# Softmax scaling of two query tiles moved from VectorE to GpSimd, with the softmax stages rescheduled and the x chunk loaded in one DMA

A Trainium2 kernel in raw Bass, reviewed for correctness before it was run.

## The reference

~~~python
import numpy as np
import jax
import jax.numpy as jnp
def _softmax(x, axis=-1):
    return jax.nn.softmax(x, axis=axis)
def _gelu(x):
    return jax.nn.gelu(x, approximate=True)
def _silu(x):
    return jax.nn.silu(x)
def _sigmoid(x):
    return jax.nn.sigmoid(x)
def _layernorm(x, axis=-1, eps=1e-5):
    m = jnp.mean(x, axis=axis, keepdims=True)
    v = jnp.var(x, axis=axis, keepdims=True)
    return (x - m) / jnp.sqrt(v + eps)
def _scatter_add(tgt, idx, src, axis=0):
    return tgt.at[idx].add(src)
def _segment_sum(src, seg, n):
    return jax.ops.segment_sum(src, seg, n)
kernel_name = 'mk_conv_preact_d1_conv_nhwc64_5c4015'
def setup_inputs(seed: int = 0):
    np.random.seed(seed)
    _w = jnp.asarray
    def _rec_inputs():
        import jax
        import jax.numpy as jnp
        _gk = jax.random.key(seed)
        x = -0.0004039 + 1 * jax.random.normal(jax.random.fold_in(_gk, 1), (1, 512, 384, 64), jnp.float32)
        return x
    x = _rec_inputs()
    def _L0_conv_setup():
        import jax, jax.numpy as jnp
        import numpy as np
        INF = 1000000000.0
        EPS = 1e-05
        def layer_norm(x, g, b):
            mu = jnp.mean(x, axis=-1, keepdims=True)
            var = jnp.mean(jnp.square(x - mu), axis=-1, keepdims=True)
            return (x - mu) * jax.lax.rsqrt(var + EPS) * g + b
        key = jax.random.key(seed)
        ks = jax.random.split(key, 12)
        B, S, N = (1, 512, 384)
        c_in, c_hid, c_z, H = (64, 32, 128, 8)
        d = c_hid * H
        sc = lambda fan: 1.0 / np.sqrt(fan)
        return {'m': jax.random.normal(ks[0], (B, S, N, c_in), jnp.float32), 'z': jax.random.normal(ks[1], (B, N, N, c_z), jnp.float32), 'mask': jnp.ones((B, N, N), jnp.float32), 'gamma_m': jnp.ones((c_in,), jnp.float32), 'beta_m': jnp.zeros((c_in,), jnp.float32), 'gamma_z': jnp.ones((c_z,), jnp.float32), 'beta_z': jnp.zeros((c_z,), jnp.float32), 'w_z': jax.random.normal(ks[2], (c_z, H), jnp.float32) * sc(c_z), 'b_z': jnp.zeros((H,), jnp.float32), 'w_v': jax.random.normal(ks[3], (c_in, d), jnp.float32) * sc(c_in), 'b_v': jnp.zeros((d,), jnp.float32), 'w_g': jax.random.normal(ks[4], (c_in, d), jnp.float32) * sc(c_in), 'b_g': jnp.zeros((d,), jnp.float32), 'w_o': jax.random.normal(ks[5], (d, c_in), jnp.float32) * sc(d), 'b_o': jnp.zeros((c_in,), jnp.float32)}
    _L0_conv_all = _L0_conv_setup()
    _L0_conv_in = {k: v for k, v in _L0_conv_all.items() if k in ('z', 'mask', 'gamma_m', 'beta_m', 'gamma_z', 'beta_z', 'w_z', 'b_z', 'w_v', 'b_v', 'w_g', 'b_g', 'w_o', 'b_o', )}
    del _L0_conv_all
    return {
        "x": x,
        "L0_conv_z": _L0_conv_in["z"],
        "L0_conv_mask": _L0_conv_in["mask"],
        "L0_conv_gamma_m": _L0_conv_in["gamma_m"],
        "L0_conv_beta_m": _L0_conv_in["beta_m"],
        "L0_conv_gamma_z": _L0_conv_in["gamma_z"],
        "L0_conv_beta_z": _L0_conv_in["beta_z"],
        "L0_conv_w_z": _L0_conv_in["w_z"],
        "L0_conv_b_z": _L0_conv_in["b_z"],
        "L0_conv_w_v": _L0_conv_in["w_v"],
        "L0_conv_b_v": _L0_conv_in["b_v"],
        "L0_conv_w_g": _L0_conv_in["w_g"],
        "L0_conv_b_g": _L0_conv_in["b_g"],
        "L0_conv_w_o": _L0_conv_in["w_o"],
        "L0_conv_b_o": _L0_conv_in["b_o"],
    }
def reference(x, L0_conv_z, L0_conv_mask, L0_conv_gamma_m, L0_conv_beta_m, L0_conv_gamma_z, L0_conv_beta_z, L0_conv_w_z, L0_conv_b_z, L0_conv_w_v, L0_conv_b_v, L0_conv_w_g, L0_conv_b_g, L0_conv_w_o, L0_conv_b_o):
    import jax
    import jax.numpy as jnp
    def _L0_conv_ref(m, z, mask, gamma_m, beta_m, gamma_z, beta_z, w_z, b_z, w_v, b_v, w_g, b_g, w_o, b_o):
        import jax, jax.numpy as jnp
        import numpy as np
        INF = 1000000000.0
        EPS = 1e-05
        def layer_norm(x, g, b):
            mu = jnp.mean(x, axis=-1, keepdims=True)
            var = jnp.mean(jnp.square(x - mu), axis=-1, keepdims=True)
            return (x - mu) * jax.lax.rsqrt(var + EPS) * g + b
        B, S, N, c_in = m.shape
        H = w_z.shape[-1]
        C = w_v.shape[-1] // H
        zn = layer_norm(z, gamma_z, beta_z)
        logits = jnp.einsum('bqkz,zh->bhqk', zn, w_z) + b_z[None, :, None, None]
        logits = logits + (INF * (mask - 1.0))[:, None, :, :]
        w = jax.nn.softmax(logits, axis=-1)
        mn = layer_norm(m, gamma_m, beta_m)
        v = (mn @ w_v + b_v).reshape(B, S, N, H, C)
        o = jnp.einsum('bhqk,bskhc->bsqhc', w, v)
        g = jax.nn.sigmoid(mn @ w_g + b_g).reshape(B, S, N, H, C)
        out = (o * g).reshape(B, S, N, H * C) @ w_o + b_o
        return out
    def _gn(v, G=32, eps=1e-5):
        B_, H_, W_, C_ = v.shape
        g = v.reshape(B_, H_, W_, G, C_ // G)
        m = jnp.mean(g, axis=(1, 2, 4), keepdims=True)
        s = jnp.var(g, axis=(1, 2, 4), keepdims=True)
        return ((g - m) / jnp.sqrt(s + eps)).reshape(v.shape)
    def _ln_c(v, eps=1e-6):
        m = jnp.mean(v, axis=-1, keepdims=True)
        s = jnp.var(v, axis=-1, keepdims=True)
        return (v - m) / jnp.sqrt(s + eps)
    def _ln_t(v, eps=1e-5):
        m = jnp.mean(v, axis=-1, keepdims=True)
        s = jnp.var(v, axis=-1, keepdims=True)
        return (v - m) / jnp.sqrt(s + eps)
    def _to_tokens(v):
        B_, H_, W_, C_ = v.shape
        return v.reshape(B_, H_ * W_, C_)
    def _from_tokens(t, like):
        return t.reshape(like.shape)
    x = x + _L0_conv_ref(_gn(x), L0_conv_z, L0_conv_mask, L0_conv_gamma_m, L0_conv_beta_m, L0_conv_gamma_z, L0_conv_beta_z, L0_conv_w_z, L0_conv_b_z, L0_conv_w_v, L0_conv_b_v, L0_conv_w_g, L0_conv_b_g, L0_conv_w_o, L0_conv_b_o)
    return x
_drawn_inputs = setup_inputs
def setup_inputs(seed=0):
    import zlib
    import numpy as np
    out = dict(_drawn_inputs(seed))
    spreads = {'L0_conv_gamma_m': (1.0, 0.6),
     'L0_conv_beta_m': (0.0, 0.1),
     'L0_conv_gamma_z': (1.0, 0.6),
     'L0_conv_beta_z': (0.0, 2.0),
     'L0_conv_b_z': (0.0, 2.0),
     'L0_conv_b_v': (0.0, 0.1),
     'L0_conv_b_g': (0.0, 2.0),
     'L0_conv_b_o': (0.0, 0.1)}
    factors = {}
    for name, (base, spread) in spreads.items():
        noise = np.random.default_rng([zlib.crc32(name.encode()), seed]).standard_normal(out[name].shape)
        drawn = base * np.exp(spread * noise) if base else spread * noise
        out[name] = jnp.asarray(drawn.astype(out[name].dtype))
    for name, factor in factors.items():
        out[name] = (out[name] * factor).astype(out[name].dtype)
    return out
~~~

## The kernel before

This version passed the check below.

Parts that the change does not touch are left out, as marked.

~~~python
from contextlib import ExitStack
import concourse.bass as bass
from concourse import mybir
F32 = mybir.dt.float32
F16 = mybir.dt.float16
I32 = mybir.dt.int32
ALU = mybir.AluOpType
ACT = mybir.ActivationFunctionType
AX_X = mybir.AxisListType.X
ABSMAX = bass.bass_isa.ReduceOp.absmax
P = 128
EPS = 1e-5
INF = 1e9
W_SCALE = 2.0 ** 14
W_TARGET = 2.0 ** 7
R = 8
PAIRS = 12
PERIOD = 2 * PAIRS
FIRST = 24
AHEAD = 12
AFTER = 10
def pair_weighted(nc, x, z, mask, gamma_m, beta_m, gamma_z, beta_z, w_z, b_z, w_v, b_v, w_g, b_g, w_o, b_o, out):
    _, S, N, C = x.shape
    CZ = z.shape[-1]
    H = w_z.shape[-1]
    D = w_v.shape[-1]
    HC = D // H
    T = N // P
    NG = S // R
    STEPS = NG * PAIRS
    LOOPS = (STEPS - 41 - FIRST) // PERIOD
    TAIL = FIRST + LOOPS * PERIOD
    assert (T, C, CZ, H, D) == (3, 64, 128, 8, 256)
    ZB = 16
    ITER = 6
    QT_LOOPS = N // (ZB * ITER)
    NB = T * QT_LOOPS * ITER
    XB = 128
    NX = S * N // P // XB
    PIECES = 4
    GRP = 32
    assert NX == T * QT_LOOPS
    x_rows = x.rearrange("o s (p t) c -> p (o s) (t c)", t=T)
    out_rows = out.rearrange("o s (p t) c -> p (o s) (t c)", t=T)
    x_flat = x.rearrange("o s n c -> (o s n c)").rearrange("(p f) -> p f", p=P)
    z_flat = z.rearrange("o (p t) k c -> p (o t k) c", t=T)
    mask_rows = mask.rearrange("o (p t) k -> p (o t) k", t=T)
    with ExitStack() as ctx:
        def sb(name, shape, dt):
            return ctx.enter_context(nc.sbuf_tensor(name, shape, dt))
        def sem(name):
            return ctx.enter_context(nc.semaphore(name))
# ... lines 53 to 73 left out
        xst3 = reg_a[:, 0:GRP * NX * 6].rearrange("p (g x s) -> p g x s", g=GRP, s=3)
        xch = reg_v[:, 0:XB * C].rearrange("p (n g e) -> p n g e", n=XB, g=GRP)
        ztr = reg_v[:, 8192:12288].rearrange("p (b j n) -> p b j n", b=2, j=4)
        lg = reg_g[:, :].rearrange("p (t h k) -> p t h k", t=T, h=H)
        zst = reg_o[:, 0:3 * N].rearrange("p (k s) -> p k s", s=3)
        zq = reg_o[:, 2304:2304 + 2 * N].rearrange("p (a k) -> p a k", a=2)
        wvg = reg_w[0:C, 0:512]
        wvg_g = reg_w[0:C, 512:1024]
# ... lines 82 to 124 left out
        esum = sb("esum", [P, H], F32)
        einv = sb("einv", [P, H], F32)
        bank = [ctx.enter_context(nc.psum_tensor(f"bank{i}", [P, 512], F32)) for i in range(8)]
        ps_o = bank[0:2]
        ps_v, ps_g, ps_p = bank[2:4], bank[5], bank[6:8]
        ps_lg, ps_back, ps_w = bank[4], bank[5], bank[6:8]
        par_load = sem("par_load")
        mask_load = sem("mask_load")
        z_load = [sem(f"z_load{i}") for i in range(6)]
        xc_load = sem("xc_load")
        xa_load = [sem(f"xa_load{i}") for i in range(2)]
        res_load = [sem(f"res_load{i}") for i in range(2)]
# ... lines 137 to 142 left out
        wmaxa_ready = sem("wmaxa_ready")
        w_ready = sem("w_ready")
        zt_pe = sem("zt_pe")
        zt_sb = sem("zt_sb")
        lg_pe = sem("lg_pe")
        lg_sb = sem("lg_sb")
        bk_pe = sem("bk_pe")
        bk_sb = sem("bk_sb")
        zst_done = sem("zst_done")
        xst_done = sem("xst_done")
        zvar_ready = sem("zvar_ready")
        zstd_ready = sem("zstd_ready")
        soft_in = sem("soft_in")
        soft_exp = sem("soft_exp")
        soft_w = sem("soft_w")
        wt_pe = sem("wt_pe")
        wh_sb = sem("wh_sb")
        wl_sb = sem("wl_sb")
        gn_part = sem("gn_part")
        gn_mm = sem("gn_mm")
        gn_var = sem("gn_var")
        gn_std = sem("gn_std")
        gn_ready = sem("gn_ready")
        ln_shifted = sem("ln_shifted")
        ln_scaled = sem("ln_scaled")
        ln_summed = sem("ln_summed")
# ... lines 169 to 194 left out
        loop_start = [0]
        def passes(eng, body):
            body(0, True)
            loop_start[0] = 1
            with eng.Fori(1, QT_LOOPS) as i:
                body(i, False)
            loop_start[0] = 0
        def steps(eng, step):
            for c in range(-AHEAD, FIRST):
                step(0, c)
            with eng.Fori(0, LOOPS) as it:
                for c in range(FIRST, FIRST + PERIOD):
                    step(it, c)
            for c in range(FIRST, FIRST + STEPS + AFTER - TAIL):
                step(LOOPS, c)
        def exists(it, c, shift):
            return not isinstance(it, int) or 0 <= PERIOD * it + c + shift < STEPS
        def wait(eng, s, it, per, n):
            if isinstance(it, int):
                if per * it + n > 0:
                    eng.wait_ge(s, per * it + n)
            else:
                assert per * loop_start[0] + n > 0
                eng.wait_ge(s, it * per + n)
        @block.sync
        def _(sp):
            sp.dma_start(wvg[:, 0:D], w_v).then_inc(par_load, 16)
            sp.dma_start(wvg[:, D:2 * D], w_g).then_inc(par_load, 16)
            sp.dma_start(bvg[:, 0:D], b_v.rearrange("(a n) -> a n", a=1)).then_inc(par_load, 16)
            sp.dma_start(bvg[:, D:2 * D], b_g.rearrange("(a n) -> a n", a=1)).then_inc(par_load, 16)
            sp.dma_start(wo[:, :, :], w_o.rearrange("(a p) n -> p a n", a=2)).then_inc(par_load, 16)
            sp.dma_start(wz[:, :], w_z).then_inc(par_load, 16)
            sp.dma_start(vec[:, 0:1], gamma_z.rearrange("(p a) -> p a", a=1)).then_inc(par_load, 16)
            sp.dma_start(vec[:, 1:2], beta_z.rearrange("(p a) -> p a", a=1)).then_inc(par_load, 16)
            sp.dma_start(vec[0:C, 2:3], gamma_m.rearrange("(p a) -> p a", a=1)).then_inc(par_load, 16)
            sp.dma_start(vec[0:C, 3:4], beta_m.rearrange("(p a) -> p a", a=1)).then_inc(par_load, 16)
            sp.dma_start(brow[:, 0:H], b_z.rearrange("(a n) -> a n", a=1)).then_inc(par_load, 16)
            sp.dma_start(brow[:, H:H + C], b_o.rearrange("(a n) -> a n", a=1)).then_inc(par_load, 16)
            def at(n, size):
                return n * size if isinstance(n, int) else sp.snap(n * size)
            def load_z(k, slot):
                sp.dma_start(z_buf[slot], z_flat[:, bass.ds(k, ZB), :]).then_inc(z_load[slot], 16)
            def load_chunk(f, part):
                size = XB * C // PIECES
                sp.dma_start(xch.rearrange("p n g e -> p (n g e)")[:, part * size:(part + 1) * size],
                             x_flat[:, bass.ds(f + part * size, size)]).then_inc(xc_load, 16)
            def feed(i, more):
                for b in range(ITER):
                    if b < PIECES:
                        f = at(i, XB * C)
                        if b == 0 and not (isinstance(i, int) and i == 0):
                            taken = at(i, 1)
                            sp.wait_ge(xst_done, taken)
                        load_chunk(f, b)
                    if more:
                        k = at((i + 1) * ITER + b, ZB)
                        turned, measured = at(i * ITER + (b + 1), 4), at(i * ITER + (b + 1), 1)
                        sp.wait_ge(zt_pe, turned)
                        sp.wait_ge(zst_done, measured)
                        load_z(k, b)
            for n in range(ITER):
                load_z(n * ZB, n)
            feed(0, True)
            with sp.Fori(1, T * QT_LOOPS - 1) as i:
                feed(i, True)
            feed(T * QT_LOOPS - 1, False)
            def load_x(row, slot):
                sp.dma_start(xa[:, slot, :, :].rearrange("p (s t) c -> p s (t c)", t=T),
                             x_rows[:, bass.ds(row, R), :]).then_inc(xa_load[slot], 16)
            def load_res(row, slot):
                sp.dma_start(ob[:, slot, :, :, :].rearrange("p s t c -> p s (t c)"),
                             x_rows[:, bass.ds(row, R), :]).then_inc(res_load[slot], 16)
            sp.wait_ge(zt_pe, 4 * NB)
            sp.wait_ge(zst_done, NB)
            load_x(0, 0)
            load_x(R, 1)
            sp.wait_ge(soft_in, 2 * T)
            for m in range(2):
                load_res(m * R, m)
# ... lines 274 to 284 left out
            def count(it, per, n):
                return per * it + n if isinstance(it, int) else sp.snap(it * per + n)
            def step(it, c):
                if c % 2 == 0 and exists(it, c, -1):
                    q = c - 1
                    f, a = q // 4, q % 4 // 2
                    wait(sp, glo_sb, it, PERIOD, q + 1)
                    sp.sem_inc(turn_next, 1)
                    sp.dma_start_transpose(
                        gt[:, f % 3, a, :, :, :].rearrange("p l s n -> p (l s) n"),
                        gh[:, f % 2, a, :, :, :].rearrange("p l s n -> p (l s n)")).then_inc(gt_turn[f % 2][a], 16)
                if c % 12 == 8 and exists(it, c, 16):
                    m = (c + 4) // PAIRS + 1
                    wait(sp, xlo_done, it, 2, m + 1)
# ... lines 299 to 301 left out
                    if exists(it, c, 16 + PERIOD):
                        load_x(count(it, 2 * R, (m + 2) * R), m % 2)
                if c % 12 == 9 and exists(it, c, -21):
                    n = (c - 21) // PAIRS
                    row, ended = count(it, 2 * R, n * R), count(it, 2 * T, T * (n + 1))
                    sp.wait_ge(fin_sb, ended)
                    sp.dma_start(out_rows[:, bass.ds(row, R), :],
                                 ob[:, n % 2, :, :, :].rearrange("p s t c -> p s (t c)"))\
                      .then_inc(out_store[n % 2], 16)
                if c % 12 == 11 and exists(it, c, 1) and exists(it, c, -23):
                    n = (c - 23) // PAIRS
                    row, stored = count(it, 2 * R, (n + 2) * R), count(it, 16, 16 * (n // 2 + 1))
# ... lines 314 to 319 left out
        def _(pool):
# ... lines 321 to 331 left out
                               pattern=[[0, 2], [-1, C]], channel_multiplier=1).then_inc(consts, 1)
            pool.wait_ge(consts, 7)
            for c in (C - 1, 2 * C - 1):
                pool.memset(drop_m[:, c:c + 1], 0.0).then_inc(consts, 1)
                pool.memset(bias_sel[:, c:c + 1], 1.0).then_inc(consts, 1)
            pool.memset(ones_row[:, :], 1.0).then_inc(consts, 1)
            pool.memset(mean_m[:, :], 1.0 / P).then_inc(consts, 1)
            pool.memset(wzc[:, :], 0.0).then_inc(consts, 1)
            pool.memset(eps_c[:, :], EPS).then_inc(consts, 1)
            pool.memset(mhalf[:, :], -0.5).then_inc(consts, 1)
            pool.wait_ge(wmax_ready, 1)
            pool.partition_all_reduce(wmaxa[:, :], wmax[:, :], P, ABSMAX).then_inc(wmaxa_ready, 1)
            for t in range(T):
                if t:
                    pool.wait_ge(soft_in, 2 * t)
                pool.dma_start(mk[:, :], mask_rows[:, t, :]).then_inc(mask_load, 16)
            pool.wait_ge(zt_pe, 4 * NB)
            pool.wait_ge(zst_done, NB)
            for b in range(2):
                pool.memset(xs[:, b, :, :, C - 1:C], 1.0).then_inc(xs_const, 1)
                pool.memset(xs[:, b, :, :, 2 * C - 1:2 * C], 0.0).then_inc(xs_const, 1)
            pool.wait_ge(gn_ready, 2)
            mean_b = gn_mean[:, :].unsqueeze(1).broadcast_to([P, R * T, C])
            rstd_b = gn_rstd[:, :].unsqueeze(1).broadcast_to([P, R * T, C])
            bo_b = bzo[:, H:H + C].unsqueeze(1).broadcast_to([P, R * T, C])
            lnm_b = ln_mean[:, :].unsqueeze(2).broadcast_to([P, R * T, C])
            lnr_b = ln_rstd[:, :].unsqueeze(2).broadcast_to([P, R * T, C])
            def normalise(it, e):
                a = xa[:, e, :, :]
                wait(pool, xa_load[e], it, 16, 16)
                pool.tensor_tensor(a, a, mean_b, op=ALU.subtract).then_inc(ln_shifted, 1)
                wait(pool, ln_shifted, it, 2, e + 1)
                pool.tensor_tensor(a, a, rstd_b, op=ALU.mult).then_inc(ln_scaled, 1)
                wait(pool, ln_mean_ok, it, 2, e + 1)
                pool.tensor_tensor(a, a, lnm_b, op=ALU.subtract).then_inc(ln_centred, 1)
                wait(pool, ln_var_ok, it, 2, e + 1)
                pool.tensor_tensor(ln_rstd[:, :], ln_var[:, :], mhalf[:, :], op=ALU.pow).then_inc(ln_rstd_ok, 1)
                wait(pool, ln_rstd_ok, it, 2, e + 1)
                pool.tensor_tensor(a, a, lnr_b, op=ALU.mult).then_inc(ln_normed, 1)
                wait(pool, xhi_done, it, 2, e + 1)
                lo = xs[:, e, :, :, C:2 * C - 1].rearrange("p t s c -> p s t c")
# ... lines 373 to 375 left out
            def residual(it, e):
                r = ob[:, e, :, :, :].rearrange("p s t c -> p (s t) c")
                wait(pool, res_load[e], it, 16, 16)
                pool.tensor_tensor(r, r, bo_b, op=ALU.add).then_inc(res_ready, 1)
            normalise(0, 0)
            normalise(0, 1)
# ... lines 382 to 390 left out
        def _(act):
            def deviation(t):
                act.wait_ge(zvar_ready, t + 1)
                act.activation(zq[:, 1, :], zq[:, 0, :], ACT.Sqrt).then_inc(zstd_ready, 1)
            def exponentials(t, half):
                act.wait_ge(soft_in, 2 * t + half + 1)
                for h in range(4 * half, 4 * half + 4):
                    act.activation(lg[:, t, h, :], lg[:, t, h, :], ACT.Exp, bias=nmax[:, h:h + 1],
                                   accum_out=esum[:, h:h + 1]).then_inc(soft_exp, 1)
            def weights_hi(t, half):
                for k in range(T):
                    w = (2 * t + half) * T + k
                    act.wait_ge(wt_pe, w + 1)
                    act.activation(wth[:, k, 4 * half:4 * half + 4, t * P:(t + 1) * P],
                                   ps_w[w % 2][:, :].rearrange("p (h q) -> p h q", h=4), ACT.Copy)\
                       .then_inc(wh_sb, 1)
            for t in range(T):
                def turn(i, first, t=t):
                    for b in range(ITER + 1):
                        n = t * QT_LOOPS * ITER + b
                        if b < ITER:
                            wait(act, lg_pe, i, ITER, n - 1)
                            for j in range(4):
                                wait(act, zt_pe, i, 4 * ITER, 4 * n + j + 1)
                                act.activation(ztr[:, b % 2, j, :], bank[j][:, :], ACT.Copy).then_inc(zt_sb, 1)
                        if b:
                            wait(act, lg_pe, i, ITER, n)
                            wait(act, bk_pe, i, ITER, n - 1)
                            act.activation(lraw[:, :], ps_lg[:, :], ACT.Copy).then_inc(lg_sb, 1)
                        if first and t:
                            if b == 0:
                                deviation(t - 1)
                            if b in (2, 3):
                                exponentials(t - 1, b - 2)
                            if b in (4, 5):
                                weights_hi(t - 1, b - 4)
                passes(act, turn)
            def square(m):
                act.activation(sq, xa[:, m % 2, :, :], ACT.Square).then_inc(ln_squared, 1)
            def store_hi(m):
                act.activation(xs[:, m % 2, :, :, 0:C - 1].rearrange("p t s c -> p s t c"),
                               xa[:, m % 2, :, 0:C - 1].rearrange("p (s t) c -> p s t c", t=T), ACT.Copy)\
                   .then_inc(xhi_done, 1)
            act.wait_ge(gn_var, 1)
            act.activation(gn[:, 5, :], gn[:, 4, :], ACT.Sqrt).then_inc(gn_std, 1)
            deviation(T - 1)
            exponentials(T - 1, 0)
            act.wait_ge(ln_centred, 1)
            square(0)
            exponentials(T - 1, 1)
            weights_hi(T - 1, 0)
            act.wait_ge(ln_normed, 1)
            store_hi(0)
            weights_hi(T - 1, 1)
            def step(it, c):
                two = lambda off: (off % PERIOD) // PAIRS
# ... lines 447 to 463 left out
                if exists(it, c, 0):
# ... lines 465 to 468 left out
                    act.activation(gh[:, f % 2, hp // 2, 0, :, hp % 2 * C:(hp % 2 + 1) * C],
                                   gated[:, q % 2, :, :], ACT.Copy).then_inc(ghi_sb, 1)
                m, at = (c + 10) // PAIRS + 1, (c + 10) % PAIRS
                if at == 0 and exists(it, c, 22):
                    wait(act, ln_centred, it, 2, m + 1)
# ... lines 474 to 482 left out
        def _(dve):
            links = [0]
            def link(ins):
                ins.then_inc(dlink, 1)
                links[0] += 1
# ... lines 488 to 492 left out
            dve.tensor_copy(beta_sel[:, 2 * C - 1:2 * C], vec[0:C, 3:4])
            dve.tensor_scalar(wvg_g[:, :], wvg[:, :], vec[0:C, 2:3], None, ALU.mult)
            dve.tensor_scalar(wz_g[:, :], wz[:, :], vec[:, 0:1], None, ALU.mult)
            dve.tensor_scalar(beta_zb[:, :], mean_m[:, :], float(P), vec[:, 1:2], ALU.mult, ALU.mult)\
               .then_inc(prep_w, 1)
            dve.wait_ge(wprod, 1)
            dve.tensor_copy(wzc[:, 0:H], bank[7][:, 0:H])
            dve.tensor_copy(bzo[:, :], bank[7][:, H:2 * H + C])
            link(dve.tensor_copy(wfull[:, :], bank[6][:, :]))
            for i in range(2):
                dve.tensor_reduce(wmax[:, i:i + 1], wfull[:, i * D:(i + 1) * D], axis=AX_X, op=ALU.max,
# ... lines 504 to 506 left out
            dve.wait_ge(wmaxa_ready, 1)
            link(dve.tensor_scalar(wmaxa[:, :], wmaxa[:, :], 1e-30, None, ALU.max))
            link(dve.tensor_scalar(wpow[:, :].bitcast(I32), wmaxa[:, :].bitcast(I32), 0x7F800000, None,
                                   ALU.bitwise_and))
            link(dve.reciprocal(wscale[:, :], wpow[:, :]))
            dve.tensor_scalar(wback[:, :], wpow[:, :], 1.0 / W_TARGET, None, ALU.mult)
            link(dve.tensor_scalar(wscale[:, :], wscale[:, :], W_TARGET, None, ALU.mult))
            dve.tensor_tensor(oscale[:, :], wback[:, 0:1], wback[:, 2:3], op=ALU.mult)
            for i in range(2):
                dve.tensor_scalar(wvg_hi[:, i * D:(i + 1) * D], wfull[:, i * D:(i + 1) * D], wscale[:, i:i + 1],
                                  None, ALU.mult)
            link(dve.tensor_scalar(wo_hi[:, :, :], wo[:, :, :], wscale[:, 2:3], None, ALU.mult))
            for i in range(2):
                dve.scalar_tensor_tensor(wvg_lo[:, i * D:(i + 1) * D], wfull[:, i * D:(i + 1) * D],
                                         wscale[:, i:i + 1], wvg_hi[:, i * D:(i + 1) * D], ALU.mult, ALU.subtract)
            dve.scalar_tensor_tensor(wo_lo[:, :, :], wo[:, :, :], wscale[:, 2:3], wo_hi[:, :, :],
                                     ALU.mult, ALU.subtract).then_inc(w_ready, 1)
            def variance(t):
                dve.wait_ge(zst_done, (t + 1) * QT_LOOPS * ITER)
                dve.tensor_scalar(zq[:, 0, :], zst[:, :, 2], 1.0 / CZ, EPS, ALU.mult, ALU.add)\
                   .then_inc(zvar_ready, 1)
                dve.wait_ge(zvar_ready, t + 1)
            def scale_rows(t):
                dve.wait_ge(mask_load, 16 * (t + 1))
                link(dve.tensor_scalar(mk[:, :], mk[:, :], -1.0, INF, ALU.add, ALU.mult))
                dve.wait_ge(zstd_ready, t + 1)
                link(dve.reciprocal(zq[:, 0, :], zq[:, 1, :]))
            def biased(t, half):
                hs = slice(4 * half, 4 * half + 4)
                dve.wait_ge(bk_sb, (t + 1) * QT_LOOPS * ITER)
                link(dve.tensor_tensor(lg[:, t, hs, :], lg[:, t, hs, :],
                                       zq[:, 0, :].unsqueeze(1).broadcast_to([P, 4, N]), op=ALU.mult))
                for h in range(4 * half, 4 * half + 4):
                    last = dve.scalar_tensor_tensor(lg[:, t, h, :], lg[:, t, h, :], bzo[:, h:h + 1], mk[:, :],
                                                    ALU.add, ALU.add)
                link(last)
                dve.tensor_reduce(nmax[:, hs], lg[:, t, hs, :], axis=AX_X, op=ALU.max, negate=True)\
                   .then_inc(soft_in, 1)
            def normalised(t, half):
                hs = slice(4 * half, 4 * half + 4)
                dve.wait_ge(soft_exp, H * t + 4 * half + 4)
                link(dve.reciprocal(einv[:, hs], esum[:, hs]))
                link(dve.tensor_scalar(einv[:, hs], einv[:, hs], W_SCALE, None, ALU.mult))
                dve.tensor_tensor(lg[:, t, hs, :], lg[:, t, hs, :],
                                  einv[:, hs].unsqueeze(2).broadcast_to([P, 4, N]), op=ALU.mult)\
                   .then_inc(soft_w, 1)
            def weights_lo(t, half):
                for k in range(T):
                    w = (2 * t + half) * T + k
                    dve.wait_ge(wh_sb, w + 1)
                    at = (slice(None), k, slice(4 * half, 4 * half + 4), slice(t * P, (t + 1) * P))
                    dve.tensor_tensor(wtl[at], ps_w[w % 2][:, :].rearrange("p (h q) -> p h q", h=4), wth[at],
                                      op=ALU.subtract).then_inc(wl_sb, 1)
            for t in range(T):
                def measure(i, first, t=t):
                    def keep_logits(b):
                        n = t * QT_LOOPS * ITER + b
                        wait(dve, bk_pe, i, ITER, n + 1)
                        dve.tensor_copy(
                            lg[:, t, :, bass.ds(i * (ITER * ZB) + b * ZB, ZB)]
                            .rearrange("p h (j k) -> p h j k", k=4),
                            ps_back[:, :].rearrange("p (k j h) -> p h j k", k=4, j=4)[:, 0:H, :, :])\
                           .then_inc(bk_sb, 1)
                    for b in range(ITER):
                        if first and t:
                            if b == 0:
                                variance(t - 1)
                            if b == 1:
                                scale_rows(t - 1)
                            if b in (1, 2):
                                biased(t - 1, b - 1)
                            if b in (3, 4):
                                normalised(t - 1, b - 3)
                            if b == 5:
                                weights_lo(t - 1, 0)
                        n = t * QT_LOOPS * ITER + b
                        wait(dve, z_load[b], i, 16, 16 * (n // ITER + 1))
                        for k in range(0, ZB, 2):
                            last = dve.bn_stats(zst[:, bass.ds(i * (ITER * ZB) + (b * ZB + k), 2), :]
                                                .rearrange("p k s -> p (k s)"),
                                                z_buf[b][:, k:k + 2, :].rearrange("p k c -> p c k"))
                        last.then_inc(zst_done, 1)
                        if b >= 2:
                            keep_logits(b - 2)
                    if first and t:
                        weights_lo(t - 1, 1)
                    m = t * QT_LOOPS
                    keep_logits(ITER - 2)
                    wait(dve, xc_load, i, 16 * PIECES, 16 * PIECES * (m + 1))
                    for g in range(GRP):
                        last = dve.bn_stats(xst[:, g, bass.ds(i + m, 1), :].rearrange("p x s -> p (x s)"),
                                            xch[:, :, g, :])
                        if g == GRP // 2:
                            keep_logits(ITER - 1)
                    last.then_inc(xst_done, 1)
                passes(dve, measure)
            cnt = 2 * NX
            dve.wait_ge(xst_done, NX)
            link(dve.tensor_reduce(gn[:, 0, :], xst3[:, :, :, 1], axis=AX_X, op=ALU.add))
            link(dve.tensor_scalar(gn[:, 0, :], gn[:, 0, :], 1.0 / cnt, None, ALU.mult))
            nop = dve.tensor_copy(gn[:, 1, :], gn[:, 0, :])
            nop.then_inc(gn_part, 1)
            link(dve.tensor_tensor(tmp, xst3[:, :, :, 1], gn[:, 0, :].unsqueeze(2).broadcast_to([P, GRP, cnt]),
                                   op=ALU.subtract))
            link(dve.tensor_tensor(tmp, tmp, tmp, op=ALU.mult))
            link(dve.tensor_reduce(gn[:, 2, :], tmp, axis=AX_X, op=ALU.add))
            link(dve.tensor_reduce(gn[:, 3, :], xst3[:, :, :, 2], axis=AX_X, op=ALU.add))
            link(dve.scalar_tensor_tensor(gn[:, 2, :], gn[:, 2, :], float(XB), gn[:, 3, :], ALU.mult, ALU.add))
            dve.wait_ge(gn_mm, 1)
            for e in range(2):
                dve.tensor_copy(gn_mean[:, :].rearrange("p (g e) -> p g e", e=2)[:, :, e], ps_w[1][:, 0:GRP])
            link(dve.tensor_tensor(gn[:, 3, :], gn[:, 0, :], ps_w[1][:, 0:GRP], op=ALU.subtract))
            link(dve.tensor_tensor(gn[:, 3, :], gn[:, 3, :], gn[:, 3, :], op=ALU.mult))
            dve.scalar_tensor_tensor(gn[:, 2, :], gn[:, 2, :], 1.0 / (cnt * XB), gn[:, 3, :],
                                     ALU.mult, ALU.add).then_inc(gn_part, 1)
            dve.wait_ge(gn_mm, 2)
            dve.tensor_scalar(gn[:, 4, :], ps_w[1][:, GRP:2 * GRP], EPS, None, ALU.add).then_inc(gn_var, 1)
            dve.wait_ge(gn_std, 1)
            link(dve.reciprocal(gn[:, 3, :], gn[:, 5, :]))
            for e in range(2):
                dve.tensor_copy(gn_rstd[:, :].rearrange("p (g e) -> p g e", e=2)[:, :, e], gn[:, 3, :])\
                   .then_inc(gn_ready, 1)
            def mean_of(m):
                dve.tensor_reduce(ln_sum[:, :], xa[:, m % 2, :, :], axis=AX_X, op=ALU.add).then_inc(ln_summed, 1)
            def variance_of(m):
                dve.tensor_reduce(ln_ssq[:, :], sq, axis=AX_X, op=ALU.add).then_inc(ln_ssummed, 1)
            def mean_out():
                dve.tensor_scalar(ln_mean[:, :], ln_sum[:, :], 1.0 / C, None, ALU.mult).then_inc(ln_mean_ok, 1)
            def variance_out():
                dve.tensor_scalar(ln_var[:, :], ln_ssq[:, :], 1.0 / C, EPS, ALU.mult, ALU.add)\
                   .then_inc(ln_var_ok, 1)
            variance(T - 1)
            scale_rows(T - 1)
            biased(T - 1, 0)
            dve.wait_ge(ln_scaled, 1)
            mean_of(0)
            dve.wait_ge(ln_summed, 1)
            mean_out()
            biased(T - 1, 1)
            dve.wait_ge(ln_squared, 1)
            variance_of(0)
# ... lines 648 to 653 left out
            def step(it, c):
# ... lines 655 to 668 left out
                if exists(it, c, 0):
# ... lines 670 to 675 left out
                    dve.scalar_tensor_tensor(gated[:, q % 2, :, :],
                                             ps_o[q % 2][:, :].rearrange("p (s n) -> p s n", s=R), 1.0 / W_SCALE,
                                             gate[:, f % 2, :, heads], ALU.mult, ALU.mult).then_inc(gated_sb, 1)
                if c % 4 == 0 and exists(it, c, -12):
                    f = c // 4 - 3
# ... lines 681 to 684 left out
                    dve.scalar_tensor_tensor(o, ps_p[f % 2][:, :].rearrange("p (s c) -> p s c", s=R), oscale[:, 0:1], o,
                                             ALU.mult, ALU.add).then_inc(fin_sb, 1)
                m, at = c // PAIRS + 2, c % PAIRS
                if at == 0 and exists(it, c, 24):
# ... lines 689 to 700 left out
        def _(pe):
# ... lines 702 to 712 left out
            pe.wait_ge(w_ready, 1)
            def turn_weights(t, half):
                pe.wait_ge(soft_w, 2 * t + half + 1)
                for k in range(T):
                    w = (2 * t + half) * T + k
                    if w >= 2:
                        pe.wait_ge(wl_sb, w - 1)
                    for j in range(4):
                        blk = lg[:, t, 4 * half + j, :].rearrange("p (k t) -> p t k", t=T)[:, k, :]
                        last = nc.tensor.transpose(ps_w[w % 2][:, j * P:(j + 1) * P], blk, ident[:, :])
                    last.then_inc(wt_pe, 1)
            for t in range(T):
                def logits(i, first, t=t):
                    for b in range(ITER + 2):
                        n = t * QT_LOOPS * ITER + b
                        if b < ITER:
                            wait(pe, z_load[b], i, 16, 16 * (n // ITER + 1))
                            for j in range(4):
                                wait(pe, zt_sb, i, 4 * ITER, 4 * n + j - 3)
                                for k in range(4):
                                    last = nc.tensor.transpose(bank[j][:, k * P:(k + 1) * P],
                                                               z_buf[b][:, 4 * j + k, :], ident[:, :])
                                last.then_inc(zt_pe, 1)
                        if b >= 2:
                            wait(pe, lg_sb, i, ITER, n - 1)
                            wait(pe, bk_sb, i, ITER, n - 2)
                            for k in range(4):
                                last = nc.tensor.transpose(ps_back[:, k * P:(k + 1) * P],
                                                           lraw[:, k * P:(k + 1) * P], ident[:, :])
                            last.then_inc(bk_pe, 1)
                        if 1 <= b <= ITER:
                            wait(pe, zt_sb, i, 4 * ITER, 4 * n)
                            wait(pe, lg_sb, i, ITER, n - 1)
                            for j in range(4):
                                last = mm(ps_lg[32 * j:32 * j + 32, :], wzc[:, :], ztr[:, (b - 1) % 2, j, :],
                                          start=True, stop=True)
                            last.then_inc(lg_pe, 1)
                        if first and t and b in (4, 5):
                            turn_weights(t - 1, b - 4)
                passes(pe, logits)
            pe.wait_ge(wl_sb, 2 * T * (T - 1))
            for i, src in enumerate((1, 2)):
                pe.wait_ge(gn_part, i + 1)
                mm(ps_w[1][:, i * GRP:(i + 1) * GRP], mean_m[:, :], gn[:, src, :], start=True, stop=True)\
                    .then_inc(gn_mm, 1)
            pe.wait_ge(gn_ready, 2)
            turn_weights(T - 1, 0)
            turn_weights(T - 1, 1)
            pe.wait_ge(bk_sb, NB)
            def step(it, c):
                two = lambda off: (off % PERIOD) // PAIRS
                def average(hh):
                    q, t, h = c, c % PAIRS // 4, 2 * (c % 4) + hh
                    for k in range(T):
# ... lines 767 to 770 left out
                        mm(o, w_hi, v_lo, start=False, stop=False)
                        last = mm(o, w_lo, v_hi, start=False, stop=k == T - 1)
                    if hh == 1:
                        last.then_inc(o_pe, 1)
                def project(it, q, ps, done, free, buffers, off):
                    if not exists(it, q, 0):
                        return
                    if q % 4 == 0:
                        wait(pe, xt_turn[two(q)][q % PAIRS // 4], it, 16, 16 * (q // PERIOD + 1))
                    wait(pe, free, it, PERIOD, q - buffers + 1)
                    for s in range(2):
                        x_t = xt[:, two(q), q % PAIRS // 4, 2 * (q % 4) + s, :]
                        mm(ps[:, s * D:(s + 1) * D], x_t, wvg_hi[:, off:off + D], start=True, stop=False)
                        last = mm(ps[:, s * D:(s + 1) * D], x_t, wvg_lo[:, off:off + D], start=False, stop=True)
                    last.then_inc(done, 1)
                if exists(it, c, 0):
                    wait(pe, gated_sb, it, PERIOD, c - 1)
# ... lines 788 to 795 left out
                if exists(it, c, -8):
# ... lines 797 to 801 left out
                    for row in range(2 * (q % 4), 2 * (q % 4) + 2):
                        o = ps_p[f % 2][:, row * C:(row + 1) * C]
                        for a in range(2):
# ... lines 805 to 807 left out
                            last = mm(o, g_lo, wo_hi[:, a, :], start=False, stop=a == 1)
                    last.then_inc(p_pe, 1)
            steps(pe, step)
_INS = ["x"] + ["L0_conv_" + n for n in ("z", "mask", "gamma_m", "beta_m", "gamma_z", "beta_z", "w_z", "b_z",
                                         "w_v", "b_v", "w_g", "b_g", "w_o", "b_o")]
def kernel(**inputs):
# ... lines 814 to 818 left out
    for name in _INS:
        a = np.ascontiguousarray(inputs[name])
        arrays[f"in_{name}"] = a
        args.append(nc.dram_tensor(f"in_{name}", a.shape, mybir.dt.from_np(a.dtype), kind="ExternalInput").ap())
    args.append(nc.dram_tensor("out", arrays["in_x"].shape, F32, kind="ExternalOutput").ap())
# ... lines 824 to 826 left out
~~~

## The change

The change takes two large broadcast multiplies off VectorE during the z pass: logits by the inverse deviation, and exponentials by the inverse sum. For the first two query tiles GpSimd now does them through the shared helpers `divide_std` and `divide_sum`, paced by `zinv_ready`, `lg_scaled` and `esum_inv`. The last tile keeps both multiplies on VectorE. Exponentials, transposes and high/low weight splitting move to later slots to cover GpSimd's latency, and the four-piece x load becomes one DMA per pass.

~~~diff
--- before.py
+++ after.py
@@ -36,9 +36,8 @@
     QT_LOOPS = N // (ZB * ITER)
     NB = T * QT_LOOPS * ITER
     XB = 128
     NX = S * N // P // XB
-    PIECES = 4
     GRP = 32
     assert NX == T * QT_LOOPS
     x_rows = x.rearrange("o s (p t) c -> p (o s) (t c)", t=T)
     out_rows = out.rearrange("o s (p t) c -> p (o s) (t c)", t=T)
@@ -151,9 +150,12 @@
         zst_done = sem("zst_done")
         xst_done = sem("xst_done")
         zvar_ready = sem("zvar_ready")
         zstd_ready = sem("zstd_ready")
+        zinv_ready = sem("zinv_ready")
+        lg_scaled = sem("lg_scaled")
         soft_in = sem("soft_in")
+        esum_inv = sem("esum_inv")
         soft_exp = sem("soft_exp")
         soft_w = sem("soft_w")
         wt_pe = sem("wt_pe")
         wh_sb = sem("wh_sb")
@@ -215,8 +217,16 @@
                     eng.wait_ge(s, per * it + n)
             else:
                 assert per * loop_start[0] + n > 0
                 eng.wait_ge(s, it * per + n)
+        def divide_std(eng, t, half):
+            hs = slice(4 * half, 4 * half + 4)
+            return eng.tensor_tensor(lg[:, t, hs, :], lg[:, t, hs, :],
+                                     zq[:, 0, :].unsqueeze(1).broadcast_to([P, 4, N]), op=ALU.mult)
+        def divide_sum(eng, t, half):
+            hs = slice(4 * half, 4 * half + 4)
+            return eng.tensor_tensor(lg[:, t, hs, :], lg[:, t, hs, :],
+                                     einv[:, hs].unsqueeze(2).broadcast_to([P, 4, N]), op=ALU.mult)
         @block.sync
         def _(sp):
             sp.dma_start(wvg[:, 0:D], w_v).then_inc(par_load, 16)
             sp.dma_start(wvg[:, D:2 * D], w_g).then_inc(par_load, 16)
@@ -233,26 +243,21 @@
             def at(n, size):
                 return n * size if isinstance(n, int) else sp.snap(n * size)
             def load_z(k, slot):
                 sp.dma_start(z_buf[slot], z_flat[:, bass.ds(k, ZB), :]).then_inc(z_load[slot], 16)
-            def load_chunk(f, part):
-                size = XB * C // PIECES
-                sp.dma_start(xch.rearrange("p n g e -> p (n g e)")[:, part * size:(part + 1) * size],
-                             x_flat[:, bass.ds(f + part * size, size)]).then_inc(xc_load, 16)
             def feed(i, more):
-                for b in range(ITER):
-                    if b < PIECES:
-                        f = at(i, XB * C)
-                        if b == 0 and not (isinstance(i, int) and i == 0):
-                            taken = at(i, 1)
-                            sp.wait_ge(xst_done, taken)
-                        load_chunk(f, b)
-                    if more:
-                        k = at((i + 1) * ITER + b, ZB)
-                        turned, measured = at(i * ITER + (b + 1), 4), at(i * ITER + (b + 1), 1)
-                        sp.wait_ge(zt_pe, turned)
-                        sp.wait_ge(zst_done, measured)
-                        load_z(k, b)
+                f = at(i, XB * C)
+                if not (isinstance(i, int) and i == 0):
+                    taken = at(i, 1)
+                    sp.wait_ge(xst_done, taken)
+                sp.dma_start(xch.rearrange("p n g e -> p (n g e)"), x_flat[:, bass.ds(f, XB * C)])\
+                  .then_inc(xc_load, 16)
+                for b in range(ITER if more else 0):
+                    k = at((i + 1) * ITER + b, ZB)
+                    turned, measured = at(i * ITER + (b + 1), 4), at(i * ITER + (b + 1), 1)
+                    sp.wait_ge(zt_pe, turned)
+                    sp.wait_ge(zst_done, measured)
+                    load_z(k, b)
             for n in range(ITER):
                 load_z(n * ZB, n)
             feed(0, True)
             with sp.Fori(1, T * QT_LOOPS - 1) as i:
@@ -340,12 +345,19 @@
             pool.memset(eps_c[:, :], EPS).then_inc(consts, 1)
             pool.memset(mhalf[:, :], -0.5).then_inc(consts, 1)
             pool.wait_ge(wmax_ready, 1)
             pool.partition_all_reduce(wmaxa[:, :], wmax[:, :], P, ABSMAX).then_inc(wmaxa_ready, 1)
-            for t in range(T):
-                if t:
-                    pool.wait_ge(soft_in, 2 * t)
-                pool.dma_start(mk[:, :], mask_rows[:, t, :]).then_inc(mask_load, 16)
+            pool.dma_start(mk[:, :], mask_rows[:, 0, :]).then_inc(mask_load, 16)
+            for t in range(T - 1):
+                pool.wait_ge(bk_sb, (t + 1) * QT_LOOPS * ITER)
+                pool.wait_ge(zinv_ready, t + 1)
+                for half in range(2):
+                    divide_std(pool, t, half).then_inc(lg_scaled, 1)
+                pool.wait_ge(soft_in, 2 * (t + 1))
+                pool.dma_start(mk[:, :], mask_rows[:, t + 1, :]).then_inc(mask_load, 16)
+                for half in range(2):
+                    pool.wait_ge(esum_inv, 2 * t + half + 1)
+                    divide_sum(pool, t, half).then_inc(soft_w, 1)
             pool.wait_ge(zt_pe, 4 * NB)
             pool.wait_ge(zst_done, NB)
             for b in range(2):
                 pool.memset(xs[:, b, :, :, C - 1:C], 1.0).then_inc(xs_const, 1)
@@ -419,12 +431,13 @@
                             act.activation(lraw[:, :], ps_lg[:, :], ACT.Copy).then_inc(lg_sb, 1)
                         if first and t:
                             if b == 0:
                                 deviation(t - 1)
-                            if b in (2, 3):
-                                exponentials(t - 1, b - 2)
                             if b in (4, 5):
-                                weights_hi(t - 1, b - 4)
+                                exponentials(t - 1, b - 4)
+                            if b == 6:
+                                weights_hi(t - 1, 0)
+                                weights_hi(t - 1, 1)
                 passes(act, turn)
             def square(m):
                 act.activation(sq, xa[:, m % 2, :, :], ACT.Square).then_inc(ln_squared, 1)
             def store_hi(m):
@@ -527,16 +540,19 @@
                    .then_inc(zvar_ready, 1)
                 dve.wait_ge(zvar_ready, t + 1)
             def scale_rows(t):
                 dve.wait_ge(mask_load, 16 * (t + 1))
-                link(dve.tensor_scalar(mk[:, :], mk[:, :], -1.0, INF, ALU.add, ALU.mult))
+                dve.tensor_scalar(mk[:, :], mk[:, :], -1.0, INF, ALU.add, ALU.mult)
                 dve.wait_ge(zstd_ready, t + 1)
-                link(dve.reciprocal(zq[:, 0, :], zq[:, 1, :]))
+                dve.reciprocal(zq[:, 0, :], zq[:, 1, :]).then_inc(zinv_ready, 1)
             def biased(t, half):
                 hs = slice(4 * half, 4 * half + 4)
-                dve.wait_ge(bk_sb, (t + 1) * QT_LOOPS * ITER)
-                link(dve.tensor_tensor(lg[:, t, hs, :], lg[:, t, hs, :],
-                                       zq[:, 0, :].unsqueeze(1).broadcast_to([P, 4, N]), op=ALU.mult))
+                if t < T - 1:
+                    dve.wait_ge(lg_scaled, 2 * t + half + 1)
+                else:
+                    dve.wait_ge(bk_sb, NB)
+                    link(divide_std(dve, t, half))
+                dve.wait_ge(zinv_ready, t + 1)
                 for h in range(4 * half, 4 * half + 4):
                     last = dve.scalar_tensor_tensor(lg[:, t, h, :], lg[:, t, h, :], bzo[:, h:h + 1], mk[:, :],
                                                     ALU.add, ALU.add)
                 link(last)
@@ -544,13 +560,16 @@
                    .then_inc(soft_in, 1)
             def normalised(t, half):
                 hs = slice(4 * half, 4 * half + 4)
                 dve.wait_ge(soft_exp, H * t + 4 * half + 4)
+                if t:
+                    dve.wait_ge(soft_w, 2 * t)
                 link(dve.reciprocal(einv[:, hs], esum[:, hs]))
-                link(dve.tensor_scalar(einv[:, hs], einv[:, hs], W_SCALE, None, ALU.mult))
-                dve.tensor_tensor(lg[:, t, hs, :], lg[:, t, hs, :],
-                                  einv[:, hs].unsqueeze(2).broadcast_to([P, 4, N]), op=ALU.mult)\
-                   .then_inc(soft_w, 1)
+                last = dve.tensor_scalar(einv[:, hs], einv[:, hs], W_SCALE, None, ALU.mult)
+                last.then_inc(esum_inv, 1)
+                if t == T - 1:
+                    dve.wait_ge(esum_inv, 2 * t + half + 1)
+                    divide_sum(dve, t, half).then_inc(soft_w, 1)
             def weights_lo(t, half):
                 for k in range(T):
                     w = (2 * t + half) * T + k
                     dve.wait_ge(wh_sb, w + 1)
@@ -572,14 +591,12 @@
                             if b == 0:
                                 variance(t - 1)
                             if b == 1:
                                 scale_rows(t - 1)
-                            if b in (1, 2):
-                                biased(t - 1, b - 1)
                             if b in (3, 4):
-                                normalised(t - 1, b - 3)
+                                biased(t - 1, b - 3)
                             if b == 5:
-                                weights_lo(t - 1, 0)
+                                normalised(t - 1, 0)
                         n = t * QT_LOOPS * ITER + b
                         wait(dve, z_load[b], i, 16, 16 * (n // ITER + 1))
                         for k in range(0, ZB, 2):
                             last = dve.bn_stats(zst[:, bass.ds(i * (ITER * ZB) + (b * ZB + k), 2), :]
@@ -587,18 +604,20 @@
                                                 z_buf[b][:, k:k + 2, :].rearrange("p k c -> p c k"))
                         last.then_inc(zst_done, 1)
                         if b >= 2:
                             keep_logits(b - 2)
-                    if first and t:
-                        weights_lo(t - 1, 1)
                     m = t * QT_LOOPS
                     keep_logits(ITER - 2)
-                    wait(dve, xc_load, i, 16 * PIECES, 16 * PIECES * (m + 1))
+                    if first and t:
+                        normalised(t - 1, 1)
+                    wait(dve, xc_load, i, 16, 16 * (m + 1))
                     for g in range(GRP):
                         last = dve.bn_stats(xst[:, g, bass.ds(i + m, 1), :].rearrange("p x s -> p (x s)"),
                                             xch[:, :, g, :])
                         if g == GRP // 2:
                             keep_logits(ITER - 1)
+                        if first and t and g in (12, 24):
+                            weights_lo(t - 1, g // 12 - 1)
                     last.then_inc(xst_done, 1)
                 passes(dve, measure)
             cnt = 2 * NX
             dve.wait_ge(xst_done, NX)
@@ -746,10 +765,10 @@
                             for j in range(4):
                                 last = mm(ps_lg[32 * j:32 * j + 32, :], wzc[:, :], ztr[:, (b - 1) % 2, j, :],
                                           start=True, stop=True)
                             last.then_inc(lg_pe, 1)
-                        if first and t and b in (4, 5):
-                            turn_weights(t - 1, b - 4)
+                        if first and t and b in (6, 7):
+                            turn_weights(t - 1, b - 6)
                 passes(pe, logits)
             pe.wait_ge(wl_sb, 2 * T * (T - 1))
             for i, src in enumerate((1, 2)):
                 pe.wait_ge(gn_part, i + 1)
~~~

## The check

The check is the build for the chip, then a run in the instruction-level simulator with its race detector on. The run must end, and the outputs must be finite and agree with the reference within bounds. The ways it can end:

A. it passes
B. a data race: two accesses to the same memory (SBUF, PSUM or DRAM) that nothing orders, a PSUM bank conflict among them
C. a semaphore race: a wait that different increments can meet, or an increment or clear that is not ordered with a wait and can change what the wait sees
D. deadlock or hang: instructions wait on each other for ever, whether the build finds the cycle, the simulator stops, or the run times out
E. NaN or inf turns up in an output or on the way
F. wrong values: finite, but they differ from the reference by more than the check allows
G. a read of memory that was never written or still holds another tile's data, or an access out of bounds
H. the build refuses the kernel: no space, an operand or instruction that the hardware rules do not allow, or a check of the builder such as low-precision accumulation
I. the chip stops the program with an error

## The review, before the run

**Order on `zq`, the riskiest shared buffer.** `variance(t)` writes `zq[:, 0, :]`, ACT reads it and writes `zq[:, 1, :]`, and `scale_rows(t)` writes the reciprocal back to `zq[:, 0, :]`. That reciprocal used to be wrapped in `link`, which made VectorE wait for it. It now only does `.then_inc(zinv_ready, 1)`, so each reader must wait.

- Tiles 0 and 1: GpSimd executes `pool.wait_ge(zinv_ready, t + 1)` before `divide_std`. Safe.
- The next `variance` overwrites `zq[:, 0, :]` only after VectorE has waited for `lg_scaled` 2 and then 4. Safe.
- Tile 2 runs `variance(T - 1)`, `scale_rows(T - 1)`, `biased(T - 1, 0)` on VectorE. In `biased` the else branch does `dve.wait_ge(bk_sb, NB)`, then `link(divide_std(dve, t, half))`. Only after that comes `dve.wait_ge(zinv_ready, t + 1)`.

For tile 2, `bk_sb` reached 72 through `keep_logits` calls long before, so that wait says nothing about the reciprocal. The last wait ahead of the reciprocal is on `zstd_ready`, which covers ACT's work. The next VectorE instruction, `tensor_tensor`, therefore reads `zq[:, 0, :]` with no semaphore after its writer. The wait to 3 on `zinv_ready` and the `link` both come after the read.

The Trainium skill's VectorE page says program order and the pipeline drain do not make a same-engine read-after-write safe; a semaphore wait does. The old kernel follows that throughout: `variance` waits on its own `zvar_ready`, and dependent VectorE steps go through `link`. A detector that demands those waits reports this pair.

**`mk`.** The in-place `tensor_scalar` lost its `link`, but the later reciprocal's `zinv_ready` covers it, and every `scalar_tensor_tensor` follows the wait. The next mask DMA waits for `soft_in` 2 or 4. Loads reach 16, 32, 48 against the same waits. Safe.

**`lg`.** `bk_sb` 24 or 48 precedes GpSimd's scaling and `lg_scaled` precedes the bias. `soft_in` precedes Exp, `soft_exp` then `esum_inv` precede `divide_sum`, and `soft_w` precedes the transposes. Safe for tiles 0 and 1.

**`einv`.** Rewriting it for tile t waits for `soft_w` at 2t, so GpSimd has finished reading. For tile 2, `dve.wait_ge(esum_inv, 2 * t + half + 1)` stands before `divide_sum`, which is the placement `biased` lacks. Safe.

**`soft_w` with two incrementing engines.** GpSimd gives 1 to 4. VectorE waits for 4 before giving 5 and 6. No ambiguous wait.

**Deadlock in the first pass of t = 1 or 2.**
- ACT's Exp at b = 4 and 5 needs `biased` at VectorE b = 3 and 4; these need GpSimd, earlier PE work and earlier ACT work such as `deviation` at b = 0.
- PE's `turn_weights` at b = 6 needs `esum_inv` from VectorE b = 5.
- Its third transpose waits for `wl_sb`, supplied at g = 12 after ACT's `weights_hi`.
- `keep_logits(5)` at g = 16 needs PE's b = 7 transposes, which precede the second `turn_weights`.
- The last transpose of half 1 needs `weights_lo` at g = 24. No cycle.

**PSUM.** `ps_w[w % 2]` still alternates: ACT reads, VectorE waits `wh_sb`, PE waits `wl_sb` at w - 1. PE's later wait for 12 matches 2 tiles x 2 halves x 3. Safe.

**x load.** One 8192-element row per partition, 12 loads covering 98304. `xc_load` grows by 16 and the wait is 16(m + i + 1). Reuse waits for `xst_done`, still on the final g = 31 `bn_stats`. Safe.

**Numerics, shapes, build.** The products and broadcast shapes are unchanged. GpSimd already runs fp32 `tensor_tensor` with broadcasts, and no operand is in PSUM.

**Least trust:** the else branch of `biased`, where tile 2 reads the reciprocal before the `zinv_ready` wait.

Chances: A 8%, B 85%, C 2%, D 2%, E 0.5%, F 1%, G 0.5%, H 0.5%, I 0.5%.

Forecast: B.

## The result

The version failed with a data race.

~~~text
RaceCondition: Single-core race (core 0)
READ(reg_o) without proper synchronization with prior op WRITE(reg_o) which is DVE instruction #1122, but this READ is only synchronized with DVE instructions through #1120.
Prior Instruction I-4828 : DVE Reciprocal wait:S[zstd_ready]>=3 out=[dt.float32@reg_o_set+2304:[[3072, 128], [1, 384]]] in=[dt.float32@reg_o_set+2688:[[3072, 128], [1, 384]]]  update:S[zinv_ready]++1
Current Instruction I-4830 : DVE TensorTensor wait:S[bk_sb]>=72 out=[dt.float32@reg_g_set+6144:[[9216, 128], [1, 1536]]] in=[dt.float32@reg_g_set+6144:[[9216, 128], [1, 1536]], dt.float32@reg_o_set+2304:[[3072, 128], [0, 4], [1, 384]]] op=AluOpType.mult  update:S[dlink]++1
~~~

## The repair

A later version passed the same check. Against the failing version:

~~~diff
--- before.py
+++ after.py
@@ -540,24 +540,24 @@
                    .then_inc(zvar_ready, 1)
                 dve.wait_ge(zvar_ready, t + 1)
             def scale_rows(t):
                 dve.wait_ge(mask_load, 16 * (t + 1))
                 dve.tensor_scalar(mk[:, :], mk[:, :], -1.0, INF, ALU.add, ALU.mult)
                 dve.wait_ge(zstd_ready, t + 1)
                 dve.reciprocal(zq[:, 0, :], zq[:, 1, :]).then_inc(zinv_ready, 1)
             def biased(t, half):
                 hs = slice(4 * half, 4 * half + 4)
+                dve.wait_ge(zinv_ready, t + 1)
                 if t < T - 1:
                     dve.wait_ge(lg_scaled, 2 * t + half + 1)
                 else:
                     dve.wait_ge(bk_sb, NB)
                     link(divide_std(dve, t, half))
-                dve.wait_ge(zinv_ready, t + 1)
                 for h in range(4 * half, 4 * half + 4):
                     last = dve.scalar_tensor_tensor(lg[:, t, h, :], lg[:, t, h, :], bzo[:, h:h + 1], mk[:, :],
                                                     ALU.add, ALU.add)
                 link(last)
                 dve.tensor_reduce(nmax[:, hs], lg[:, t, hs, :], axis=AX_X, op=ALU.max, negate=True)\
                    .then_inc(soft_in, 1)
             def normalised(t, half):
                 hs = slice(4 * half, 4 * half + 4)
                 dve.wait_ge(soft_exp, H * t + 4 * half + 4)
~~~

## Which parts matter

Each of these was run through the same check:

- only the part of the repair at lines 549 to 549 (from `if t < T - 1:`) of the failing version: passed the check
- only the part of the repair at lines 554 to 554 (from `dve.wait_ge(zinv_ready, t + 1)`) of the failing version: failed with a data race, as before

## Why

**The fault.** The change makes GpSimd do the deviation multiply for tiles 0 and 1 and leaves tile 2 on VectorE. In `scale_rows` the reciprocal lost its `link` and became `dve.reciprocal(zq[:, 0, :], zq[:, 1, :]).then_inc(zinv_ready, 1)`. That line announces completion but does not make VectorE wait, so every reader needs a wait ahead of it.

For tiles 0 and 1 the reader is GpSimd, and `pool.wait_ge(zinv_ready, t + 1)` stands before `divide_std`. For tile 2 `biased` reads first, in its else branch, and waits for `zinv_ready` afterwards:

- `dve.wait_ge(bk_sb, NB)`
- `link(divide_std(dve, t, half))`
- `dve.wait_ge(zinv_ready, t + 1)`

**How the message comes about.** The numbers identify the place. The read of `reg_o` at 2304 is `zq[:, 0, :]`, and the reciprocal's input at 2688 is 2304 + 384, which is `zq[:, 1, :]`. The output at `reg_g` 6144 is 2 x 8 x 384, so t = 2 and half = 0; half 1 would start at 7680. `S[zstd_ready]>=3` agrees with t = 2, and 72 is `NB` = 3 x 4 x 6.

The order on VectorE is `variance(T - 1)`, `scale_rows(T - 1)`, `biased(T - 1, 0)`. The reciprocal is DVE #1122. The multiply waits only for `bk_sb`, which `keep_logits` on VectorE brought to 72 before this stage. That wait says nothing about the reciprocal.

The newest ordering before it comes from `dve.wait_ge(zvar_ready, t + 1)` and, through ACT, `zstd_ready`. Both reach back to the `tensor_scalar` in `variance`. If only engine instructions are numbered, that is #1120 and the `mk` update is #1121. This fits "only synchronized with DVE instructions through #1120", but the numbering rule is not shown.

The old kernel wrapped the reciprocal in `link`. The rest of `link`'s body is left out, but that version passed.

**The repair.** The added `dve.wait_ge(zinv_ready, t + 1)` at the top of `biased` is the cure, and that part alone passed the check. For tile 2 it waits for 3, a count reached only when tile 2's reciprocal completes, since the two earlier increments belong to tiles 0 and 1. This orders the write before the read, so it removes the race and does not merely silence the report.

Deleting the later wait has no part in the cure. Alone, it still failed with a data race. Once the early wait is there, the later one asks for the same value of the same semaphore and adds nothing.

**What the evidence does not settle.** The message of the deletion-only run is not printed, so it is not shown which pair it named. The failing run reports one pair. Since the version with only the added wait passed, no other fault of the change shows in this check.

## On a chip

The fault may do harm on a chip: the Trainium skill's VectorE page reports that neither program order nor the pipeline drain makes a same-engine read-after-write safe, with stale reads measured when no semaphore or other DVE instruction stands between. A stale read here would multiply logits by the variance plus EPS that `variance` left in `zq[:, 0, :]`, giving finite wrong weights. The page's measured patterns differ from this 384-column read, so whether this pair really reads stale data is not run.

## The review in hindsight

The forecast was right, and so was the named place. The deciding step was to list each reader of `zq[:, 0, :]` after the reciprocal's `link` was replaced by a bare increment, and to take the last tile apart from the first two. There it noted that the `bk_sb` wait "says nothing about the reciprocal" and that "The wait to 3 on `zinv_ready` and the `link` both come after the read". The tool reported that pair.

The comparison with `normalised`, where the `esum_inv` wait stands before `divide_sum`, showed the missing placement by the code alone. The review did not say that only half 0 is exposed: half 1 of tile 2 runs after half 0's `zinv_ready` wait. That is a small omission. Its account of `mk`, `einv`, `soft_w`, PSUM and the x load is consistent with the passing run of the added wait.

## What to carry to other kernels

When a helper that increments and waits is replaced by a bare `.then_inc`, list every reader of that output and find a wait on the new semaphore, another wait that covers the write, or an explicit drain ahead of each one, including readers on the writer's own engine. When work moves to another engine for some trips only, trace the trips that stay behind as a separate case. A wait placed after the read, or a wait for a count that was reached before the write was issued, does not order that write before the read.
